# A change to a kernel

A Trainium2 kernel in raw Bass. Each change is traced through the code before it is run; then its result is given, and at the end why.

## The inputs

From the reference program:

~~~python
kernel_name = 'mk_adaln_d1_jaxref_r4_3edea1'
~~~

The reference program's inputs, by name, type and shape:

~~~text
L0_attn_x: float32 [8, 1024, 256]
L0_attn_Wq: float32 [256, 256]
L0_attn_bq: float32 [256]
L0_attn_Wk: float32 [256, 256]
L0_attn_bk: float32 [256]
L0_attn_Wv: float32 [256, 256]
L0_attn_bv: float32 [256]
L0_attn_Wp: float32 [256, 256]
L0_attn_bp: float32 [256]
L0_ffn_wqkv: float32 [2, 256, 1536]
L0_ffn_q_scale: float32 [2, 64]
L0_ffn_k_scale: float32 [2, 64]
L0_ffn_wo: float32 [2, 512, 256]
L0_ffn_ln_g: float32 [2, 256]
L0_ffn_ln_b: float32 [2, 256]
L0_ffn_w1: float32 [2, 256, 1364]
L0_ffn_b1: float32 [2, 1364]
L0_ffn_w2: float32 [2, 682, 256]
L0_ffn_b2: float32 [2, 256]
L0_c: float32 [8, 256]
L0_wmod: float32 [256, 1536]
~~~

## The kernel

This version passes the check below. Parts that the changes do not touch are left out, as marked.

~~~python
from contextlib import ExitStack
import numpy as np
import concourse.bass as bass
from concourse import mybir
F32 = mybir.dt.float32
F32R = mybir.dt.float32r
BF16 = mybir.dt.bfloat16
I32 = mybir.dt.int32
ALU = mybir.AluOpType
ACT = mybir.ActivationFunctionType
AX = mybir.AxisListType
P = 128
B, T, C = 8, 1024, 256
TB = T // P
CK = C // P
# ... lines 16 to 49 left out
    def __init__(self, nc, ctx):
        self.nc, self.ctx, self.all, self.signals = nc, ctx, [], []
# ... lines 52 to 54 left out
def prime(nc, signals):
    with nc.Block() as block:
# ... lines 57 to 82 stand in the diff
    def before(self, i, n):
        return self.at(i, n - self.per)
class Chain(Signal):
    def start(self, eng, i):
        self.eng, self.i, self.seen = eng, i, 0
# ... lines 88 to 99 left out
    chain.step(eng.scalar_tensor_tensor(out=tmp, in0=tmp, scalar=-0.5, in1=v, op0=ALU.mult, op1=ALU.mult))
    return eng.scalar_tensor_tensor(out=y, in0=tmp, scalar=1.5, in1=y, op0=ALU.add, op1=ALU.mult)
# ... lines 102 to 119 left out
        exp_done = sems.enter_context(nc.semaphore("m_exp_done"))
# ... lines 121 to 125 left out
        stored = sems.enter_context(nc.semaphore("m_stored"))
# ... lines 127 to 202 left out
MATRICES = (0, CK, 1, CK + 1)
# ... lines 204 to 223 left out
    closing = [x for g, n in later_groups for x in step_fills(g, n, 0, "closing")]
# ... lines 225 to 227 left out
ORDERS = fill_orders()
SLOT_OF = {what: n % NSLOT for n, (what, _) in enumerate(ORDERS["body"])}
# ... lines 230 to 232 left out
    for what, _ in sorted(ORDERS["body"], key=lambda x: groups_first(x[0]) if x[0][0] in "su" else (0, ())):
# ... lines 234 to 237 left out
COUNT_OF, FILLS_OF = fill_counts()
def fills_before():
    before = {}
    for mode, order in ORDERS.items():
        last = {} if mode == "lead" else {SLOT_OF[what]: (what, at - 1) for what, at in ORDERS["body"]}
        for what, at in order:
# ... lines 244 to 246 left out
FILL_BEFORE = fills_before()
# ... lines 248 to 251 left out
        sig = lambda name, per, by=1: Signal(sems, nc, name, per, by)
        plain = lambda name: sems.enter_context(nc.semaphore(name))
# ... lines 254 to 283 left out
        e_t = sb("a_e_t", [P, 2, 4, 512])
# ... lines 285 to 295 left out
        const_made = plain("a_const_made")
        hi_split = plain("a_w_hi_split")
        lo_split = plain("a_w_lo_split")
# ... lines 299 to 309 left out
        full = {key: sig(f"a_{key[0]}_full{key[1]}", n) for key, n in FILLS_OF.items()}
        read = {key: sig(f"a_{key[0]}_read{key[1]}", n) for key, n in FILLS_OF.items()}
# ... lines 312 to 330 left out
        gated = sig("a_gated", 4)
# ... lines 332 to 340 left out
        f_stored = sig("a_f_stored", 1, 16)
# ... lines 342 to 366 left out
        rows_of = lambda dram, i: dram[i].rearrange("(t p) c -> p t c", p=P)
# ... lines 368 to 646 left out
                def read_of(what, a):
                    _, _, back, k = slot_of(what)
                    pe.wait_ge(back.sem, back.at(a, k + 1))
# ... lines 650 to 740 left out
                def meet_values(g, n, a):
                    half, s = STEPS1[n]
                    lo = max(512 * half, P * s) - 512 * half
                    for pair in range(2):
                        read_of(("s", g, n, pair), a)
                    if g == 0 and s % 2 == 0 and s >= 4 * half:
                        read_of(("v", s // 2), a)
                    if s == 0:
                        pe.wait_ge(out_read.sem, out_read.at(a, 2 * g + half))
                    for h in range(4):
                        mm = pe.matmul(outp[32 * h:32 * h + VW, lo:512], v_t[:, s, 4 * g + h, :],
                                       e_t[:, (g * NSTEP + n) % 2, h, 0:512 - lo],
                                       start=(s == 0), stop=(s == 4 * half + 3))
                    mm.then_inc(values_met.sem, 1)
# ... lines 755 to 1009 left out
NWIN = T // WIN
PAIRS = H2 // 2
NPP = NWIN * PAIRS
INNER = H2 * D2
HID = C * 4 * 2 // 3
HK = -(-HID // P)
# ... lines 1016 to 1019 left out
UNIT = 2
UT = UNIT * WIN
NU = NWIN // UNIT
FIRST = -6
TURN_LAG = 3
MEET_LAG = TURN_LAG + 1
OUT_LAG = MEET_LAG + 1
E_RING = TURN_LAG + 1
# ... lines 1028 to 1031 left out
    return [(0, w), (1, w - 1)] if w % K_RING == 0 else [(0, w - 1), (1, w)]
# ... lines 1033 to 1040 stand in the diff
    freqs = np.arange(T, dtype=f)[:, None] * (f(1.0) / f(10000.0) ** (half / f(D2)))[None, :]
# ... lines 1042 to 1045 left out
    rows = np.stack([cos * scale, sin * scale, cos / scale, sin / scale]).astype(f)
# ... lines 1047 to 1071 stand in the diff
        if pp % PAIRS == PAIRS - 1 and 0 <= (pp + 1) // PAIRS < NWIN:
            slots["t"].append(("kT", (pp + 1) // PAIRS))
# ... lines 1074 to 1078 left out
        for piece, u, m in sorted(MLP_AT.get(pp, ()), key=lambda x: x[0] == "hT"):
# ... lines 1080 to 1084 left out
        if 0 <= pp - MEET_LAG < NPP and (pp - MEET_LAG) % PAIRS == 0:
            slots["ot"].append(("oT", (pp - MEET_LAG) // PAIRS))
        if 0 <= pp - OUT_LAG < NPP and (pp - OUT_LAG) % PAIRS == PAIRS - 1:
# ... lines 1088 to 1093 stand in the diff
                final):
# ... lines 1095 to 1101 stand in the diff
        wo_p = part("wo", [P, PAIRS, C])
# ... lines 1103 to 1113 left out
        fl = sb("fl", [P, TB, C])
        fr = sb("fr", [P, TB, C])
        x1_l = sb("x1_l", [P, UNIT, C]) if final else None
        hs = sb("hs", [P, TB, P])
# ... lines 1118 to 1132 left out
        total = sb("total", [P, NPP, 2])
        share = sb("share", [P, NPP, 2])
        e = sb("e", [P, E_RING, 2, 2 * WIN])
        e_t = sb("e_t", [P, 2, 4, WIN])
        o_p = part("o", [P, PAIRS, WIN])
# ... lines 1138 to 1144 left out
        h_t = part("h_t", [P, CK, UT])
# ... lines 1146 to 1150 left out
        full = {n: sig(f"full_{n}", sum(1 for f in fills if f[0] != "oT")) for n, fills in FILLS.items()}
        read = {n: sig(f"read_{n}", len(fills)) for n, fills in FILLS.items()}
        const_made = plain("const_made")
        stage_zero = plain("stage_zero")
        raw_loaded = [plain(f"raw_loaded{n}") for n in range(7)]
        hi_split = plain("hi_split")
        lo_split = plain("lo_split")
# ... lines 1158 to 1163 stand in the diff
        f_hi = sig("f_hi", 4)
# ... lines 1165 to 1172 left out
        rotated = sig("rotated", NWIN)
# ... lines 1174 to 1184 stand in the diff
        h_lo = sig("h_lo", NU)
        gelu_done = sig("gelu_done", HK * NU)
        multiplied = sig("multiplied", 2 * NU)
        hid_hi = sig("hid_hi", 2 * NU)
        hid_lo = sig("hid_lo", 2 * NU)
        b2_added = sig("b2_added", NU)
        gated = sig("gated", NU)
        finished = sig("finished", NU)
        f_stored = [sig(f"f_stored{u}", 1, 16) for u in range(NU)]
# ... lines 1194 to 1197 left out
        def loop(eng, body):
            if turns == 1:
                body(0)
            else:
                with eng.Fori(0, turns) as i:
                    body(i)
# ... lines 1204 to 1209 stand in the diff
        w1_raw = [x[:, 0:2 * HPAD].rearrange("p (a n) -> p a n", a=2) for x in (fr_flat, ag_flat)]
# ... lines 1211 to 1214 left out
        pieces = [(wqkv_raw[n], wqkv_p[0][:, n, :], wqkv_p[1][:, n, :]) for n in range(CK)]
        pieces += [(w1_raw[n], w1_p[0][:, n, :, :], w1_p[1][:, n, :, :]) for n in range(CK)]
        pieces += [(w2_tail, w2_p[0][:, HK - 1, :], w2_p[1][:, HK - 1, :]),
                   (wo_raw, wo_p[0][:, :, :], wo_p[1][:, :, :]),
                   (w2_raw, w2_p[0][:, 0:HK - 1, :], w2_p[1][:, 0:HK - 1, :])]
        W1_PIECE, TAIL_PIECE = CK, 2 * CK
# ... lines 1221 to 1227 stand in the diff
                sp.dma_start(wqkv_raw[n], wqkv[n * P:(n + 1) * P, :]).then_inc(raw_loaded[n], 16)
            for u in range(NU // 2):
                sp.dma_start(fl[:, blocks_of(u), :], rows_of(f_in, 0, u)).then_inc(f_loaded[u // 2].sem, 16)
# ... lines 1231 to 1237 left out
            sp.dma_start(w2_tail[0:HLAST, :], w2[(HK - 1) * P:HID, :]).then_inc(raw_loaded[TAIL_PIECE], 16)
            sp.dma_start(wo_raw, wo.rearrange("(k p) c -> p k c", p=P)).then_inc(raw_loaded[TAIL_PIECE + 1], 16)
            sp.dma_start(w2_raw, w2[0:(HK - 1) * P, :].rearrange("(k p) c -> p k c", p=P))\
              .then_inc(raw_loaded[TAIL_PIECE + 2], 16)
# ... lines 1242 to 1249 stand in the diff
                for a in range(2):
# ... lines 1251 to 1253 left out
                                 .rearrange("(p m) -> p m", m=1)).then_inc(small_loaded, 16)
# ... lines 1255 to 1297 stand in the diff
                pool.memset(raw[:, :, HID:HPAD], 0.0).then_inc(stage_zero, 1)
            pool.memset(fr[:, TB - UNIT:TB, :], 0.0).then_inc(stage_zero, 1)
            pool.memset(hs[:, :, :], 0.0).then_inc(stage_zero, 1)
# ... lines 1301 to 1308 left out
            pool.affine_select(out=ident[:, :], in_=ident[:, :], compare_op=ALU.not_equal, fill=1.0, base=0,
                               pattern=[[-1, P]], channel_multiplier=1).then_inc(const_made, 1)
            m = mask[:, :, :].rearrange("p a (b n) -> p (a b) n", b=2)
            pool.affine_select(out=m[:, 0:4:3, :], in_=m[:, 0:4:3, :], compare_op=ALU.is_ge, fill=MASKED,
                               base=0, pattern=[[0, 2], [1, WIN]], channel_multiplier=-1).then_inc(const_made, 1)
# ... lines 1314 to 1319 stand in the diff
# ... lines 1320 to 1327 left out
            def body(i, closing=False):
# ... lines 1329 to 1333 left out
                def scale_k(w):
                    pool.wait_ge(summed_parts.sem, summed_parts.at(i, 2 * w + 2))
                    pool.wait_ge(inv_done.sem, inv_done.at(i, w + 1))
# ... lines 1337 to 1345 stand in the diff
                def piece_of_mlp(piece, u, m):
# ... lines 1347 to 1354 left out
# ... lines 1355 to 1361 stand in the diff
                        name, n, _ = FILL_AT[(piece, u, m)]
# ... lines 1363 to 1375 stand in the diff
                        if 0 <= pp - 1 < NPP:
# ... lines 1377 to 1383 left out
        def _(act):
# ... lines 1385 to 1387 left out
            act.wait_ge(const_made, n_const - 1)
# ... lines 1389 to 1397 stand in the diff
                    if what == "v":
                        if w >= 3:
                            act.wait_ge(pairs_met.sem, pairs_met.at(i, PAIRS * (w - 1)))
# ... lines 1401 to 1423 left out
                def exponentials(pp):
# ... lines 1425 to 1431 left out
                    ins.then_inc(exp_done.sem, 1)
                def inverse_root(done, k, seeded, out, src, log):
# ... lines 1434 to 1444 stand in the diff
                    if piece == "moments":
                        inverse_root(var_done, u + 2, rstd_seeded, rstd[:, :], var[:, :], var_log[:, :])
                    elif piece == "hT":
                        act.wait_ge(h_ready.sem, h_ready.at(i, 2 * (u + 2)))
                        act.activation(h_t[0][:, :, :], h_scaled[:, :, :], ACT.Copy).then_inc(h_hi.sem, 1)
# ... lines 1450 to 1456 stand in the diff
                        if m == HK - 1:
                            act.preload_act_table_set("natural_log_exp_and_others")
# ... lines 1459 to 1467 stand in the diff
                            for c in range(CK):
                                src, _ = wait_full(("fT", half, c))
                                act.activation(turned[0][:, c, 1 + 512 * half:513 + 512 * half], src[:, :], ACT.Copy)\
                                    .then_inc(f_hi.sem, 1)
# ... lines 1472 to 1477 stand in the diff
# ... lines 1478 to 1499 left out
                    for x in pieces_at(pp, closing):
                        if x[0] != "moments":
# ... lines 1502 to 1512 stand in the diff
                eng.activation(dst, src, ACT.Copy).then_inc(read[name].sem, 1)
            loop(act, body)
        @block.tensor
        def _(pe):
            pe.wait_ge(const_made, n_const - 1)
            def body(i, closing=False):
                def fill(what):
# ... lines 1520 to 1528 stand in the diff
                    return mm
                def turn_f(half):
                    pe.wait_ge(f_loaded[half].sem, f_loaded[half].at(i, 2))
# ... lines 1532 to 1560 left out
                def scores(pp):
# ... lines 1562 to 1566 left out
                    for j, (a, b) in enumerate(((0, 0), (1, 0), (0, 1))):
                        for hh, (slot, done) in enumerate(to):
                            rows = slice(D2 * hh, D2 * (hh + 1))
                            mm = pe.matmul(slot[:, lo:2 * WIN], q_p[a][rows, w % 2, p, :],
                                           k_p[b][rows, p, key_slots(w), :],
# ... lines 1572 to 1579 stand in the diff
                            at = (2 * hh + b) * WIN
# ... lines 1581 to 1592 stand in the diff
                            mm = pe.matmul(bank["ot"][D2 * hh:D2 * (hh + 1), p * WIN:(p + 1) * WIN],
# ... lines 1594 to 1601 stand in the diff
                                   p == 0, p == PAIRS - 1)
                    mm.then_inc(done, 1)
                def piece_of_mlp(piece, u, m):
                    if piece == "hT":
                        pe.wait_ge(normed.sem, normed.at(i, u + 2))
                        slot, done = fill((piece, u, m))
                        for c in range(CK):
                            for t in range(UNIT):
                                at = c * UT + t * P
# ... lines 1611 to 1618 stand in the diff
# ... lines 1619 to 1622 left out
                    elif piece == "w2":
                        slot, done = fill((piece, u, m))
# ... lines 1625 to 1640 stand in the diff
# ... lines 1641 to 1651 left out
                        if pp % PAIRS == 3 and 0 <= (pp + 1) // PAIRS < NWIN:
# ... lines 1653 to 1658 stand in the diff
        @block.vector
        def _(dve):
            for n, (raw, hi, lo) in enumerate(pieces):
                dve.wait_ge(hi_split, n + 1)
                dve.tensor_tensor(lo, raw, hi.bitcast(F32), ALU.subtract).then_inc(lo_split, 1)
            dve.wait_ge(const_made, n_const - 1)
# ... lines 1665 to 1673 stand in the diff
# ... lines 1674 to 1701 left out
                        dve.wait_ge(full["et"].sem, full["et"].at(i, k + 1))
# ... lines 1703 to 1719 left out
                def key_lo(w):
                    src, back = wait_full(("kT", w))
                    dve.wait_ge(k_hi.sem, k_hi.at(i, w + 1))
# ... lines 1723 to 1730 stand in the diff
                    if pp >= 2:
                        dve.wait_ge(pairs_met.sem, pairs_met.at(i, pp - 1))
                    lo = 1 if pp < PAIRS else 0
                    dve.tensor_copy(e_t[:, pp % 2, :, :].rearrange("p (h b) t -> p h b t", h=2)[:, :, lo:, :],
                                    src[:, :].rearrange("p (h b t) -> p h b t", h=2, b=2)[:, :, lo:, :])\
                        .then_inc(back, 1)
                def split_f(half):
                    for c in range(CK):
                        dve.wait_ge(f_hi.sem, f_hi.at(i, CK * half + c + 1))
                        name, _, _ = FILL_AT[("fT", half, c)]
# ... lines 1741 to 1762 stand in the diff
# ... lines 1763 to 1777 left out
                def piece_of_mlp(piece, u, m):
# ... lines 1779 to 1782 left out
                    elif piece == "hT":
                        src, back = wait_full((piece, u, m))
# ... lines 1785 to 1788 left out
# ... lines 1789 to 1797 stand in the diff
                            name, n, _ = FILL_AT[(piece, u, m)]
                            dve.wait_ge(read[name].sem, read[name].at(i, n + 1))
                            dve.sem_inc(multiplied.sem, 1)
                    elif piece == "w2":
                        src, back = wait_full((piece, u, m))
# ... lines 1803 to 1809 left out
                def late_pieces(pp):
# ... lines 1811 to 1817 stand in the diff
                        if pp == FIRST:
# ... lines 1819 to 1824 stand in the diff
                            shares(pp - 1)
                        if pp == 0:
                            dve.memset(var_tmp[:, 0:1], 0.0)
                        if 0 <= pp < NPP:
# ... lines 1829 to 1836 stand in the diff
# ... lines 1837 to 1842 left out
                    if not closing:
# ... lines 1844 to 1849 left out
                        if 0 <= pp - OUT_LAG < NPP and (pp - OUT_LAG) % PAIRS == PAIRS - 1:
# ... lines 1851 to 1858 stand in the diff
_INS = (["L0_attn_x", "L0_c", "L0_wmod"] + ["L0_attn_W" + n for n in "qkvp"] + ["L0_attn_b" + n for n in "qkvp"]
        + ["L0_ffn_" + n for n in ("wqkv", "q_scale", "k_scale", "wo", "ln_g", "ln_b", "w1", "b1", "w2", "b2")])
DEPTH = 2
def stage(nc, program, *args):
    with ExitStack() as ctx:
        sems = Semaphores(nc, ctx)
        program(nc, sems, *args)
        clear(nc, sems.all)
def build(nc, ins, tables, out, turns=B):
# ... lines 1868 to 1879 left out
        final = layer == DEPTH - 1
# ... lines 1881 to 1897 left out
~~~

## The check

Each version is built for the chip and then run in the instruction-level simulator with its race detector on. The run must end, and the outputs must be finite and agree with the reference within bounds. A version can fail by a data race, a semaphore race, a deadlock, NaN or inf, wrong values, a read of memory that it has not written, or a refusal by the build. The simulator fills memory that was never written with NaN and refuses most reads of bytes that still belong to an earlier tile.

## Change 1, to the kernel above

~~~diff
--- before.py
+++ after.py
@@ -57,26 +57,27 @@
         @block.sync
         def _(sp):
             for s in signals[0::NENG]:
-                sp.sem_inc(s.sem, s.at(0, 0))
+                sp.sem_inc(s.sem, s.at(0, -s.carry))
         @block.gpsimd
         def _(pool):
             for s in signals[1::NENG]:
-                pool.sem_inc(s.sem, s.at(0, 0))
+                pool.sem_inc(s.sem, s.at(0, -s.carry))
         @block.scalar
         def _(act):
             for s in signals[2::NENG]:
-                act.sem_inc(s.sem, s.at(0, 0))
+                act.sem_inc(s.sem, s.at(0, -s.carry))
         @block.tensor
         def _(pe):
             for s in signals[3::NENG]:
-                pe.sem_inc(s.sem, s.at(0, 0))
+                pe.sem_inc(s.sem, s.at(0, -s.carry))
         @block.vector
         def _(dve):
             for s in signals[4::NENG]:
-                dve.sem_inc(s.sem, s.at(0, 0))
+                dve.sem_inc(s.sem, s.at(0, -s.carry))
 class Signal:
-    def __init__(self, sems, nc, name, per, by=1):
+    def __init__(self, sems, nc, name, per, by=1, carry=0):
         self.sem, self.per, self.by, self.seen = sems.enter_context(nc.semaphore(name)), per, by, 0
+        self.carry = carry
         sems.signals.append(self)
     def at(self, i, n):
         return i * (self.per * self.by) + ((self.per + n) * self.by + 1)
@@ -1033,8 +1034,10 @@
 def key_slots(w):
     slots = [u % K_RING for _, u in key_blocks(w)]
     return slice(slots[0], slots[-1] + 1, max(slots[-1] - slots[0], 1))
-STEPS = NPP + OUT_LAG
-F_LATER = FIRST + 3
+SPAN = NPP - FIRST
+F_LATER = 2
+def carried(pp):
+    return pp + SPAN if pp + SPAN < NPP + OUT_LAG else None
 def rotary_tables():
     f = np.float32
     half = np.arange(0, D2, 2, dtype=f)
@@ -1047,25 +1050,34 @@
     return np.ascontiguousarray(rows.reshape(4, NWIN, P, D2).transpose(0, 2, 1, 3)).reshape(4, T, D2)
 def plan_mlp():
     plan = {}
-    put = lambda step, *piece: plan.setdefault(step, []).append(piece)
-    for u, s in ((-1, FIRST), (0, 13), (1, 21), (2, 29)):
+    put = lambda step, piece, u, m: plan.setdefault(step if step < NPP else step - SPAN, [])\
+        .append((piece, u if step < NPP else u - NU, m))
+    for u, s in ((-1, 1), (0, 13), (1, 21), (2, 29)):
         put(s, "moments", u, None)
         put(s + 1, "norm", u, None)
         put(s + 2, "hT", u, None)
         for m in range(HK):
             put(s + 3, "ag", u, m)
         put(s + 4, "product", u, None)
-        put(s + 5 + int(u < 0), "w2", u, None)
-    assert max(plan) < STEPS and sum(len(x) for x in plan.values()) == NU * (5 + HK)
+        put(s + 5, "w2", u, None)
+    assert max(plan) < NPP and sum(len(x) for x in plan.values()) == NU * (5 + HK)
     return plan
 MLP_AT = plan_mlp()
 def plan_fills():
     slots = {name: [] for name in ("p", "t", "s0", "s1", "et", "ot", "m0", "m1")}
     n_m = 0
-    for pp in range(FIRST, STEPS):
+    for pp in range(FIRST, NPP):
         if pp in (FIRST, F_LATER):
-            slots["et"].append(("fT", int(pp == F_LATER), 0))
-            slots["ot"].append(("fT", int(pp == F_LATER), 1))
+            for c, name in enumerate(("et", "ot") if pp == F_LATER else ("s0", "s1")):
+                slots[name].append(("fT", int(pp == F_LATER), c))
+        late = carried(pp)
+        if late is not None:
+            if late - TURN_LAG < NPP:
+                slots["et"].append(("et", late - TURN_LAG))
+            if late - MEET_LAG < NPP and (late - MEET_LAG) % PAIRS == 0:
+                slots["ot"].append(("oT", (late - MEET_LAG) // PAIRS))
+            if (late - OUT_LAG) % PAIRS == PAIRS - 1:
+                slots["t"].append(("wo", (late - OUT_LAG) // PAIRS))
         for what, step in (("q", -6), ("k", -5), ("v", 0)):
             if (pp - step) % PAIRS == 0 and 0 <= (pp - step) // PAIRS < NWIN:
                 slots["p"].append((what, (pp - step) // PAIRS))
@@ -1088,6 +1100,7 @@
             slots["t"].append(("wo", (pp - OUT_LAG) // PAIRS))
     return slots
 FILLS = plan_fills()
+LATE_FILLS = {("et", pp) for pp in range(NPP - TURN_LAG, NPP)} | {("oT", NWIN - 1), ("wo", NWIN - 2), ("wo", NWIN - 1)}
 FILL_AT = {f: (name, n, sum(1 for x in fills[:n] if x[0] != "oT"))
            for name, fills in FILLS.items() for n, f in enumerate(fills)}
 def layer_stage(nc, sems, pre, f_in, f_out, tables, wqkv, qs, ks, wo, lg, lb, w1, b1, w2, b2, mod_dram, x1_dram, turns,
@@ -1095,7 +1108,7 @@
     with ExitStack() as ctx:
         sb = lambda name, shape, dt=F32: ctx.enter_context(nc.sbuf_tensor(f"{pre}_{name}", shape, dt))
         ps = lambda name, shape, dt=F32: ctx.enter_context(nc.psum_tensor(f"{pre}_{name}", shape, dt))
-        sig = lambda name, per, by=1: Signal(sems, nc, f"{pre}_{name}", per, by)
+        sig = lambda name, per, by=1, carry=0: Signal(sems, nc, f"{pre}_{name}", per, by, carry)
         plain = lambda name: sems.enter_context(nc.semaphore(f"{pre}_{name}"))
         part = lambda name, shape: [sb(f"{name}_{x}", shape, F32R) for x in ("hi", "lo")]
         wqkv_p = part("wqkv", [P, CK, 3 * INNER])
@@ -1158,6 +1171,7 @@
         small_loaded = plain("small_loaded")
         tab_loaded = plain("tab_loaded")
         tab_made = plain("tab_made")
+        stores_met = plain("stores_met")
         f_loaded = [sig(f"f_loaded{half}", 2, 16) for half in range(2)]
         gate_loaded = sig("gate_loaded", 1, 16)
         x1_loaded = sig("x1_loaded", NU, 16)
@@ -1174,11 +1188,11 @@
         exp_done = sig("exp_done", NPP)
         q_hi = sig("q_hi", NWIN)
         k_hi = sig("k_hi", NWIN)
-        share_done = sig("share_done", NPP)
-        e_done = sig("e_done", NPP)
-        pairs_met = sig("pairs_met", NPP)
-        o_hi = sig("o_hi", NWIN)
-        shifted = sig("shifted", 2 * NWIN - 1, 16)
+        share_done = sig("share_done", NPP, carry=1)
+        e_done = sig("e_done", NPP, carry=1)
+        pairs_met = sig("pairs_met", NPP, carry=MEET_LAG)
+        o_hi = sig("o_hi", NWIN, carry=1)
+        shifted = sig("shifted", 2 * NWIN - 1, 16, carry=3)
         normed = sig("normed", NU)
         h_ready = sig("h_ready", 2 * NU)
         h_hi = sig("h_hi", NU)
@@ -1204,6 +1218,10 @@
             body(turns, closing=True)
         def pieces_at(pp, closing):
             return [x for x in MLP_AT.get(pp, ()) if x[1] < 0 or not closing]
+        def item_at(signal, i, n, ago):
+            return signal.at(i, n - ago * signal.per)
+        def fill_at(signal, i, n, what, ago):
+            return item_at(signal, i, n + 1, ago - int(what in LATE_FILLS))
         sample_before = lambda i, closing: turns - 1 if closing or turns == 1 else (i + (turns - 1)) % turns
         blocks_of = lambda u: slice(UNIT * (u % NU), UNIT * (u % NU) + UNIT)
         rows_of = lambda dram, i, u: dram[i, UT * (u % NU):UT * (u % NU + 1), :].rearrange("(t p) c -> p t c", p=P)
@@ -1221,7 +1239,7 @@
         n_loads = [2 if W1_PIECE <= n < TAIL_PIECE else 1 for n in range(len(pieces))]
         NSMALL = 2 + 4 + 1
         NTAB = 4 + 2
-        n_const = 8 + int(final)
+        n_const = 16 + int(final)
         @block.sync
         def _(sp):
             for n in range(CK):
@@ -1242,8 +1260,10 @@
             for n in range(4):
                 sp.dma_start(tab[:, n // 2, n % 2, :, :], tables[n].rearrange("(p w) d -> p w d", p=P))\
                   .then_inc(tab_loaded, 16)
-            for u in range(NU // 2, NU):
+            for u in range(NU // 2, NU - 1):
                 sp.dma_start(fl[:, blocks_of(u), :], rows_of(f_in, 0, u)).then_inc(f_loaded[u // 2].sem, 16)
+            if final:
+                sp.dma_start(x1_l[:, :, :], rows_of(x1_dram, turns - 1, -2)).then_inc(x1_loaded.sem, 16)
             with nc.allow_non_contiguous_dma(reason="vectors that go one value to a partition"):
                 sp.dma_start(ln_g[:, :], lg.rearrange("(k p) -> p k", p=P)).then_inc(small_loaded, 16)
                 sp.dma_start(ln_b[:, :], lb.rearrange("(k p) -> p k", p=P)).then_inc(small_loaded, 16)
@@ -1255,43 +1275,48 @@
             sp.dma_start(b2_r[:, 0, :], b2.partition_broadcast(P)).then_inc(small_loaded, 16)
             def body(i, closing=False):
                 before = sample_before(i, closing)
-                if final:
-                    sp.wait_ge(finished.sem, finished.before(i, NU))
-                    sp.dma_start(x1_l[:, :, :], rows_of(x1_dram, before, -1)).then_inc(x1_loaded.sem, 16)
-                for pp in range(FIRST, STEPS):
-                    if not closing and 0 <= pp - OUT_LAG < NPP and (pp - OUT_LAG) % PAIRS == PAIRS - 1:
+                def shift(w, ago):
+                    _, n, _ = FILL_AT[("wo", w)]
+                    sp.wait_ge(read["t"].sem, fill_at(read["t"], i, n, ("wo", w), ago))
+                    sp.dma_start(hs[1:P, w, :], fr[0:P - 1, w, P:C]).then_inc(shifted.sem, 16)
+                    if w + 1 < NWIN:
+                        sp.dma_start(hs[0:1, w + 1, :], fr[P - 1:P, w, P:C]).then_inc(shifted.sem, 16)
+                def load_unit(u, sample):
+                    sp.dma_start(fl[:, blocks_of(u), :], rows_of(f_in, sample, u)).then_inc(f_loaded[u // 2].sem, 16)
+                for pp in range(FIRST, NPP):
+                    late = carried(pp)
+                    if late is not None and (late - OUT_LAG) % PAIRS == PAIRS - 1:
+                        shift((late - OUT_LAG) // PAIRS, 1)
+                        if late == NPP + OUT_LAG - 1 and not closing:
+                            load_unit(NU - 1, i)
+                    if not closing and 0 <= pp - OUT_LAG and (pp - OUT_LAG) % PAIRS == PAIRS - 1:
                         w = (pp - OUT_LAG) // PAIRS
-                        _, n, _ = FILL_AT[("wo", w)]
-                        sp.wait_ge(read["t"].sem, read["t"].at(i, n + 1))
-                        sp.dma_start(hs[1:P, w, :], fr[0:P - 1, w, P:C]).then_inc(shifted.sem, 16)
-                        if w + 1 < NWIN:
-                            sp.dma_start(hs[0:1, w + 1, :], fr[P - 1:P, w, P:C]).then_inc(shifted.sem, 16)
+                        shift(w, 0)
                         if w % UNIT == UNIT - 1:
-                            u = w // UNIT
-                            nxt = 0 if turns == 1 else (i + 1) % turns
-                            sp.dma_start(fl[:, blocks_of(u), :], rows_of(f_in, nxt, u))\
-                              .then_inc(f_loaded[u // 2].sem, 16)
+                            load_unit(w // UNIT, 0 if turns == 1 else (i + 1) % turns)
                     for piece, u, m in pieces_at(pp, closing):
                         if piece != "w2":
                             continue
                         name, n, _ = FILL_AT[(piece, u, m)]
                         if final:
-                            sp.wait_ge(finished.sem, finished.at(i, u + 2))
+                            sp.wait_ge(finished.sem, finished.at(i, u + 3))
                         else:
                             sp.wait_ge(read[name].sem, read[name].at(i, n + 1))
+                            sp.sem_inc(stores_met, 1)
                         sp.dma_start(rows_of(f_out, before if u < 0 else i, u), fr[:, blocks_of(u), :])\
                           .then_inc(f_stored[u % NU].sem, 16)
-                        if final and not closing:
+                        if final and u == -2:
+                            sp.dma_start(x1_l[:, :, :], rows_of(x1_dram, before, -1)).then_inc(x1_loaded.sem, 16)
+                        elif final and not closing:
                             if u == -1:
                                 sp.dma_start(gate_r[:, 0, :], mod_dram[i, NMOD - 1, :].partition_broadcast(P))\
                                   .then_inc(gate_loaded.sem, 16)
-                            if u + 1 < NU - 1:
-                                sp.dma_start(x1_l[:, :, :], rows_of(x1_dram, i, u + 1)).then_inc(x1_loaded.sem, 16)
+                            sp.dma_start(x1_l[:, :, :], rows_of(x1_dram, i, u + 1)).then_inc(x1_loaded.sem, 16)
             loop(sp, body)
             for u in range(NU):
-                sp.wait_ge(f_stored[u].sem, f_stored[u].at(turns, int(u == NU - 1)))
+                sp.wait_ge(f_stored[u].sem, f_stored[u].at(turns, int(u >= NU - 2)))
             for half in range(2):
-                sp.wait_ge(f_loaded[half].sem, f_loaded[half].at(turns, 2))
+                sp.wait_ge(f_loaded[half].sem, f_loaded[half].at(turns, 2 - half))
         @block.gpsimd
         def _(pool):
             for raw in w1_raw:
@@ -1314,6 +1339,12 @@
             pool.affine_select(out=m[:, 1:3, :], in_=m[:, 1:3, :], compare_op=ALU.is_ge,
                                fill=MASKED, base=0, pattern=[[0, 2], [-1, WIN]], channel_multiplier=1)\
                 .then_inc(const_made, 1)
+            pool.memset(e[:, E_RING - 1, :, :], 0.0).then_inc(const_made, 1)
+            pool.memset(total[:, :, :], 1.0).then_inc(const_made, 1)
+            pool.memset(e_t[:, :, :, :], 0.0).then_inc(const_made, 1)
+            pool.memset(fl[:, TB - UNIT:TB, :], 0.0).then_inc(const_made, 1)
+            for x in o_p + h_t:
+                pool.memset(x[:, :, :].bitcast(F32), 0.0).then_inc(const_made, 1)
             pool.wait_ge(tab_loaded, 16 * NTAB)
             for a in range(2):
                 scales = qk_scale[:, a, :].rearrange("p (r d) -> p r d", r=2)
@@ -1337,9 +1368,9 @@
                     pool.tensor_tensor(qk_rot[:, 1, :, :], qk_rot[:, 1, :, :],
                                        inv[:, w, H2:2 * H2].unsqueeze(2).broadcast_to([P, H2, D2]), ALU.mult)\
                         .then_inc(rotated.sem, 1)
-                def share_out(pp):
+                def share_out(pp, ago=0):
                     lo = WIN if pp < PAIRS else 0
-                    pool.wait_ge(share_done.sem, share_done.at(i, pp + 1))
+                    pool.wait_ge(share_done.sem, item_at(share_done, i, pp + 1, ago))
                     weights = e[:, pp % E_RING, :, lo:]
                     pool.tensor_tensor(weights, weights, share[:, pp, :].unsqueeze(2)
                                        .broadcast_to([P, 2, 2 * WIN - lo]), ALU.mult).then_inc(e_done.sem, 1)
@@ -1355,7 +1386,7 @@
                     elif piece == "product":
                         for half in range(2):
                             ms = slice(HK // 2 * half, HK // 2 * (half + 1))
-                            pool.wait_ge(hid_hi.sem, hid_hi.at(i, 2 * (u + 1) + half + 1))
+                            pool.wait_ge(hid_hi.sem, hid_hi.at(i, 2 * (u + 2) + half + 1))
                             pool.tensor_tensor(hid_p[1][:, ms, :], ag[:, ms, 0, :], hid_p[0][:, ms, :].bitcast(F32),
                                                ALU.subtract).then_inc(hid_lo.sem, 1)
                     elif piece == "w2" and final:
@@ -1363,13 +1394,15 @@
                         pool.wait_ge(read[name].sem, read[name].at(i, n + 1))
                         if u >= 0:
                             pool.wait_ge(gate_loaded.sem, gate_loaded.at(i, 1))
-                        pool.wait_ge(x1_loaded.sem, x1_loaded.at(i, u + 2))
+                        pool.wait_ge(x1_loaded.sem, x1_loaded.at(i, u + 3))
                         rows = fr[:, blocks_of(u), :]
                         pool.tensor_tensor(rows, rows, gate_r[:, :, :].broadcast_to([P, UNIT, C]), ALU.mult)\
                             .then_inc(gated.sem, 1)
-                        pool.wait_ge(gated.sem, gated.at(i, u + 2))
+                        pool.wait_ge(gated.sem, gated.at(i, u + 3))
                         pool.tensor_tensor(rows, rows, x1_l[:, :, :], ALU.add).then_inc(finished.sem, 1)
-                for pp in range(FIRST, STEPS):
+                for pp in range(FIRST, NPP):
+                    if carried(pp) == NPP:
+                        share_out(NPP - 1, ago=1)
                     if not closing:
                         if pp % PAIRS == 1 and (pp + 3) // PAIRS < NWIN:
                             rotate((pp + 3) // PAIRS)
@@ -1389,9 +1422,9 @@
             act.preload_act_table_set("natural_log_exp_and_others")
             def body(i, closing=False):
                 act_steps.start(act, i)
-                def wait_full(what):
+                def wait_full(what, ago=0):
                     name, n, k = FILL_AT[what]
-                    act.wait_ge(full[name].sem, full[name].at(i, k + 1))
+                    act.wait_ge(full[name].sem, fill_at(full[name], i, k, what, ago))
                     return bank[name], read[name].sem
                 def take_projected(what, w):
                     src, back = wait_full((what, w))
@@ -1434,11 +1467,10 @@
                     act.wait_ge(done.sem, done.at(i, k))
                     act_steps.step(act.activation(log, src, ACT.Ln))
                     act.activation(out, log, ACT.Exp, scale=-0.5).then_inc(seeded.sem, 1)
-                def values_hi(w):
-                    act.wait_ge(pairs_met.sem, pairs_met.at(i, PAIRS * (w + 1)))
+                def values_hi(w, ago=0):
+                    act.wait_ge(pairs_met.sem, item_at(pairs_met, i, PAIRS * (w + 1), ago))
                     if w:
-                        _, _, k = FILL_AT[("wo", w - 1)]
-                        act.wait_ge(full["t"].sem, full["t"].at(i, k + 1))
+                        wait_full(("wo", w - 1), ago)
                     act.activation(o_p[0][:, :, :].rearrange("p a t -> p (a t)"), bank["ot"][:, :], ACT.Copy)\
                         .then_inc(o_hi.sem, 1)
                 def piece_of_mlp(piece, u, m):
@@ -1450,7 +1482,7 @@
                     elif piece == "ag":
                         if m == 0:
                             act.preload_act_table(ACT.Gelu)
-                            act.wait_ge(multiplied.sem, multiplied.at(i, 2 * (u + 1)))
+                            act.wait_ge(multiplied.sem, multiplied.at(i, 2 * (u + 2)))
                         src, _ = wait_full((piece, u, m))
                         act.activation(ag[:, m, 1, :], src[:, UT:2 * UT], ACT.Gelu, bias=b1_c[:, 1, m:m + 1])\
                             .then_inc(gelu_done.sem, 1)
@@ -1459,9 +1491,10 @@
                     elif piece == "product":
                         for half in range(2):
                             ms = slice(HK // 2 * half, HK // 2 * (half + 1))
-                            act.wait_ge(multiplied.sem, multiplied.at(i, 2 * (u + 1) + half + 1))
+                            act.wait_ge(multiplied.sem, multiplied.at(i, 2 * (u + 2) + half + 1))
                             act.activation(hid_p[0][:, ms, :], ag[:, ms, 0, :], ACT.Copy).then_inc(hid_hi.sem, 1)
-                for pp in range(FIRST, STEPS):
+                for pp in range(FIRST, NPP):
+                    late = carried(pp)
                     if not closing:
                         if pp in (FIRST, F_LATER):
                             half = int(pp == F_LATER)
@@ -1472,6 +1505,12 @@
                         if pp == FIRST:
                             act.wait_ge(lo_split, len(pieces))
                             act.wait_ge(small_loaded, 16 * NSMALL)
+                    if late is not None:
+                        if late - TURN_LAG < NPP:
+                            take_turned(act, i, late - TURN_LAG, ago=1)
+                        if (late - MEET_LAG) % PAIRS == PAIRS - 1:
+                            values_hi((late - MEET_LAG) // PAIRS, ago=1)
+                    if not closing:
                         if pp % PAIRS == 2 and (pp + 6) // PAIRS < NWIN:
                             take_projected("q", (pp + 6) // PAIRS)
                         if pp % PAIRS == 3 and (pp + 5) // PAIRS < NWIN:
@@ -1502,11 +1541,11 @@
                             piece_of_mlp(*x)
                 if not closing:
                     act_steps.end()
-            def take_turned(eng, i, pp):
+            def take_turned(eng, i, pp, ago=0):
                 name, n, k = FILL_AT[("et", pp)]
-                eng.wait_ge(full[name].sem, full[name].at(i, k + 1))
+                eng.wait_ge(full[name].sem, fill_at(full[name], i, k, ("et", pp), ago))
                 if pp >= 2:
-                    eng.wait_ge(pairs_met.sem, pairs_met.at(i, pp - 1))
+                    eng.wait_ge(pairs_met.sem, item_at(pairs_met, i, pp - 1, ago))
                 lo = 1 if pp < PAIRS else 0
                 dst = e_t[:, pp % 2, :, :].rearrange("p (h b) t -> p h b t", h=2)[:, :, lo:, :]
                 src = bank[name][:, :].rearrange("p (h b t) -> p h b t", h=2, b=2)[:, :, lo:, :]
@@ -1520,9 +1559,9 @@
                     name, n, _ = FILL_AT[what]
                     pe.wait_ge(read[name].sem, read[name].at(i, n))
                     return bank[name], full[name].sem
-                def read_of(what):
+                def read_of(what, ago=0):
                     name, n, _ = FILL_AT[what]
-                    pe.wait_ge(read[name].sem, read[name].at(i, n + 1))
+                    pe.wait_ge(read[name].sem, fill_at(read[name], i, n, what, ago))
                 def three(out, lhs, rhs, first, last):
                     for j, (a, b) in enumerate(((0, 0), (0, 1), (1, 0))):
                         mm = pe.matmul(out, lhs(a), rhs(b), start=(first and j == 0), stop=(last and j == 2))
@@ -1572,8 +1611,8 @@
                                            start=(j == 0), stop=(j == 2))
                             if j == 2:
                                 mm.then_inc(done, 1)
-                def turn_weights(pp):
-                    pe.wait_ge(e_done.sem, e_done.at(i, pp + 1))
+                def turn_weights(pp, ago=0):
+                    pe.wait_ge(e_done.sem, item_at(e_done, i, pp + 1, ago))
                     slot, done = fill(("et", pp))
                     for hh in range(2):
                         for b in range(1 if pp < PAIRS else 0, 2):
@@ -1581,12 +1620,12 @@
                             mm = pe.transpose(slot[:, at:at + WIN], e[:, pp % E_RING, hh, b * WIN:(b + 1) * WIN],
                                               ident[:, :])
                     mm.then_inc(done, 1)
-                def meet_values(pp):
+                def meet_values(pp, ago=0):
                     w, p = pp // PAIRS, pp % PAIRS
-                    read_of(("et", pp))
+                    read_of(("et", pp), ago)
                     if p == 0:
                         slot, _ = fill(("oT", w))
-                        read_of(("v", w))
+                        read_of(("v", w), ago)
                     first = 1 if w == 0 else 0
                     for hh in range(2):
                         for b, u in key_blocks(w):
@@ -1594,8 +1633,8 @@
                                            v[:, u % 3, 2 * p + hh, :], e_t[:, pp % 2, 2 * hh + b, :],
                                            start=(b == first), stop=(b == 1))
                     mm.then_inc(pairs_met.sem, 1)
-                def project_out(w):
-                    read_of(("oT", w))
+                def project_out(w, ago=0):
+                    read_of(("oT", w), ago)
                     slot, done = fill(("wo", w))
                     for p in range(PAIRS):
                         mm = three(slot[:, 0:C], lambda a: o_p[a][:, p, :], lambda b: wo_p[b][:, p, :],
@@ -1611,8 +1650,6 @@
                                 mm = pe.transpose(slot[:, at:at + P], hn[:, t, c * P:(c + 1) * P], ident[:, :])
                         mm.then_inc(done, 1)
                     elif piece == "ag":
-                        if u < 0 and m == 0:
-                            pe.wait_ge(lo_split, len(pieces))
                         pe.wait_ge(h_lo.sem, h_lo.at(i, u + 2))
                         slot, done = fill((piece, u, m))
                         for a in range(2):
@@ -1625,16 +1662,25 @@
                         for t in range(UNIT):
                             for m in range(HK):
                                 if t == 0 and m % (HK // 2) == 0:
-                                    pe.wait_ge(hid_lo.sem, hid_lo.at(i, 2 * (u + 1) + m // (HK // 2) + 1))
+                                    pe.wait_ge(hid_lo.sem, hid_lo.at(i, 2 * (u + 2) + m // (HK // 2) + 1))
                                 mm = three(slot[:, t * C:(t + 1) * C], lambda a: hid_p[a][:, m, t * P:(t + 1) * P],
                                            lambda b: w2_p[b][:, m, :], m == 0, m == HK - 1)
                         mm.then_inc(done, 1)
-                for pp in range(FIRST, STEPS):
+                for pp in range(FIRST, NPP):
+                    late = carried(pp)
                     if not closing:
                         if pp in (FIRST, F_LATER):
                             turn_f(int(pp == F_LATER))
                         if pp == FIRST:
                             pe.wait_ge(lo_split, CK)
+                    if late is not None:
+                        if late - TURN_LAG < NPP:
+                            turn_weights(late - TURN_LAG, ago=1)
+                        if late - MEET_LAG < NPP:
+                            meet_values(late - MEET_LAG, ago=1)
+                        if late == NPP + OUT_LAG - 1:
+                            project_out(NWIN - 1, ago=1)
+                    if not closing:
                         if pp % PAIRS == 2 and (pp + 6) // PAIRS < NWIN:
                             project("q", (pp + 6) // PAIRS)
                         if pp % PAIRS == 3 and (pp + 5) // PAIRS < NWIN:
@@ -1653,6 +1699,9 @@
                             turn_qk("kT", (pp + 1) // PAIRS)
                         if 0 <= pp - OUT_LAG < NPP and (pp - OUT_LAG) % PAIRS == PAIRS - 1:
                             project_out((pp - OUT_LAG) // PAIRS)
+                    if late == NPP:
+                        pe.wait_ge(lo_split, len(pieces))
+                        project_out(NWIN - 2, ago=1)
                     for x in sorted(pieces_at(pp, closing), key=lambda x: x[0] == "hT"):
                         piece_of_mlp(*x)
             loop(pe, body)
@@ -1665,9 +1714,9 @@
             def body(i, closing=False):
                 dve_steps.start(dve, i)
                 step = dve_steps.step
-                def wait_full(what):
+                def wait_full(what, ago=0):
                     name, n, k = FILL_AT[what]
-                    dve.wait_ge(full[name].sem, full[name].at(i, k + 1))
+                    dve.wait_ge(full[name].sem, fill_at(full[name], i, k, what, ago))
                     return bank[name], read[name].sem
                 def sum_squares(w):
                     dve.wait_ge(squared.sem, squared.at(i, w + 1))
@@ -1723,8 +1772,8 @@
                     hi, lo = (x[:, :, w % K_RING, :] for x in k_p)
                     dve.tensor_tensor(lo, src[:, :].rearrange("p (a t) -> p a t", a=PAIRS), hi.bitcast(F32),
                                       ALU.subtract).then_inc(back, 1)
-                def shares(pp):
-                    dve.wait_ge(exp_done.sem, exp_done.at(i, pp + 1))
+                def shares(pp, ago=0):
+                    dve.wait_ge(exp_done.sem, item_at(exp_done, i, pp + 1, ago))
                     dve.reciprocal(share[:, pp, :], total[:, pp, :]).then_inc(share_done.sem, 1)
                 def take_turned(pp):
                     src, back = wait_full(("et", pp))
@@ -1741,22 +1790,22 @@
                         cols = slice(1 + 512 * half, 513 + 512 * half)
                         dve.tensor_tensor(turned[1][:, c, cols], bank[name][:, :], turned[0][:, c, cols].bitcast(F32),
                                           ALU.subtract).then_inc(read[name].sem, 1)
-                def values_lo(w):
-                    dve.wait_ge(o_hi.sem, o_hi.at(i, w + 1))
+                def values_lo(w, ago=0):
+                    dve.wait_ge(o_hi.sem, item_at(o_hi, i, w + 1, ago))
                     dve.tensor_tensor(o_p[1][:, :, :].rearrange("p a t -> p (a t)"), bank["ot"][:, :],
                                       o_p[0][:, :, :].rearrange("p a t -> p (a t)").bitcast(F32), ALU.subtract)\
                         .then_inc(read["ot"].sem, 1)
-                def add_attention(w):
-                    src, back = wait_full(("wo", w))
+                def add_attention(w, ago=0):
+                    src, back = wait_full(("wo", w), ago)
                     stored = f_stored[w // UNIT]
-                    dve.wait_ge(stored.sem, stored.at(i, 1) if w // UNIT == NU - 1 else stored.at(i, 0))
+                    dve.wait_ge(stored.sem, stored.at(i, int(w // UNIT == NU - 2)))
                     dve.tensor_tensor(fr[:, w, :], src[:, 0:C], fl[:, w, :], ALU.add).then_inc(back, 1)
                 def moments(u):
                     w = UNIT * (u % NU)
-                    _, n, _ = FILL_AT[("wo", w + UNIT - 1)]
-                    count = lambda signal, n: signal.before(i, n) if u < 0 else signal.at(i, n)
-                    dve.wait_ge(read["t"].sem, count(read["t"], n + 1))
-                    dve.wait_ge(shifted.sem, count(shifted, min(2 * (w + UNIT), 2 * NWIN - 1)))
+                    last = ("wo", w + UNIT - 1)
+                    _, n, _ = FILL_AT[last]
+                    dve.wait_ge(read["t"].sem, fill_at(read["t"], i, n, last, int(u < 0)))
+                    dve.wait_ge(shifted.sem, item_at(shifted, i, min(2 * (w + UNIT), 2 * NWIN - 1), int(u < 0)))
                     for t in range(UNIT):
                         dve.bn_stats(stats[:, t, 0, :], fr[:, w + t, 0:P])
                         ins = dve.bn_stats(stats[:, t, 1, :], hs[:, w + t, :])
@@ -1789,9 +1838,9 @@
                         dve.sem_inc(back, 1)
                     elif piece == "ag":
                         if m == 0:
-                            dve.wait_ge(hid_lo.sem, hid_lo.at(i, 2 * (u + 1)))
+                            dve.wait_ge(hid_lo.sem, hid_lo.at(i, 2 * (u + 2)))
                         src, back = wait_full((piece, u, m))
-                        dve.wait_ge(gelu_done.sem, gelu_done.at(i, HK * (u + 1) + m + 1))
+                        dve.wait_ge(gelu_done.sem, gelu_done.at(i, HK * (u + 2) + m + 1))
                         dve.scalar_tensor_tensor(out=ag[:, m, 0, :], in0=src[:, 0:UT], scalar=b1_c[:, 0, m:m + 1],
                                                  in1=ag[:, m, 1, :], op0=ALU.add, op1=ALU.mult).then_inc(back, 1)
                         if m % (HK // 2) == HK // 2 - 1:
@@ -1811,7 +1860,10 @@
                     for x in pieces_at(pp, closing):
                         if x[0] in ("w2", "moments", "norm", "hT"):
                             piece_of_mlp(*x)
-                for pp in range(FIRST, STEPS):
+                for pp in range(FIRST, NPP):
+                    late = carried(pp)
+                    if late == NPP:
+                        shares(NPP - 1, ago=1)
                     if not closing:
                         if pp in (FIRST, F_LATER):
                             split_f(int(pp == F_LATER))
@@ -1819,6 +1871,12 @@
                             dve.wait_ge(const_made, n_const)
                             dve.wait_ge(tab_made, 4)
                             dve.wait_ge(small_loaded, 16 * NSMALL)
+                    if late is not None:
+                        if (late - MEET_LAG) % PAIRS == PAIRS - 1:
+                            values_lo((late - MEET_LAG) // PAIRS, ago=1)
+                        if (late - OUT_LAG) % PAIRS == PAIRS - 1:
+                            add_attention((late - OUT_LAG) // PAIRS, ago=1)
+                    if not closing:
                         if 0 <= pp < NPP:
                             scores_met(pp)
                         if 0 <= pp - 1 < NPP:
@@ -1829,8 +1887,6 @@
                             row_tops(pp)
                         if pp % PAIRS == 2 and 0 <= (pp + 2) // PAIRS < NWIN:
                             query_lo((pp + 2) // PAIRS)
-                    if pp < 0:
-                        late_pieces(pp)
                     if closing:
                         activated(pp, 0, 3)
                     else:
@@ -1851,8 +1907,7 @@
                             add_attention((pp - OUT_LAG) // PAIRS)
                         if pp % PAIRS == 1 and (pp + 3) // PAIRS < NWIN:
                             inverse_norms((pp + 3) // PAIRS)
-                    if pp >= 0:
-                        late_pieces(pp)
+                    late_pieces(pp)
                 if not closing:
                     dve_steps.end()
             loop(dve, body)
~~~

### Trace

1. Inventory of the diff.
- `prime` and `Signal`: the primed value becomes `at(0, -carry)`.
- `SPAN`, `F_LATER = 2`, `carried`: these replace the step tail.
- `plan_mlp`: unit 2's `ag`/`product`/`w2` wrap to the next sample as u=-2.
- `plan_fills`, `LATE_FILLS`: late fills of `et`, `ot`, `t`; half 0 of `fT` moves to `s0`/`s1`.
- Signals: carries 1, 1, 4, 1, 3, and the new `stores_met`.
- `item_at`, `fill_at`; `n_const` goes 8 to 16.
- SP: loads of `fl` unit 3 and `x1_l`, the shifts, the stores, the end waits.
- Pool: eight new memsets on `const_made`, and `share_out(31)` late.
- ACT, PE, DVE: late work in steps -6..-2, with MLP counts shifted by one unit.

2. Sizes. MLP starts 8 steps apart for two windows give PAIRS=4. With NWIN=8, NPP=32 and SPAN=38. `carried` gives 32..36 for pp=-6..-2 and None from -1 on. HID=682, HK=6, NU=4.

3. Carries. `share_done` and `e_done` miss only pair 31, and `shares(31)` and `share_out(31)` run at pp=-6. `pairs_met` is primed 4 short, and `meet_values(28..31)` supplies four at pp=-6..-3. `values_hi(7)` at pp=-3 waits for `at(i, 0)`. `shifted`: window 6 issues two DMAs and window 7 one, so 3 matches. `o_hi` misses one. All agree.

4. MLP counts. u=2 has moments at 29, norm at 30 and hT at 31. Then u=-2 has ag at -6, product at -5 and w2 at -4. PE's `h_lo.at(i, u + 2)` is `at(i, 0)`, all four `hT` units of the previous trip. `hid_hi`, `multiplied` and `gelu_done` now start from u+2=0. The order -2, -1, 0, 1 gives counts 1..4 in `finished`. These close.

5. Fill order. On `t`, `wo` 6 is first, at -6, and `wo` 7 comes at -2. PE calls `project_out(7)` ahead of the ordinary block, matching the plan's append order. On `et`, items 29, 30, 31 come at -6..-4 and `fT` at 2. On `ot`, `oT` 7 comes at -6 and `fT` at 2, before `oT` 0 at 4. In closing, the late fills occupy the lowest indices, so skipping later ones leaves no hole. The slot choice for MLP fills is in left-out lines.

6. Does `moments(-1)` read the right window 7? `wo` 7 is in LATE_FILLS, so `fill_at(..., 1)` becomes ago 0 at pp=1, after the fill at -2. `shifted` item 15 with ago 1 is `at(i, 0)`, met after three late shifts. Good.

7. `fl` unit 3. `load_unit(NU - 1, i)` at pp=-2 follows `shift(7, 1)`, whose wait on `read["t"]` covers `add_attention(7)` and, by DVE order, window 6. `f_loaded[1]` starts at 33, gains 16 from the initial unit 2 and 16 in the body, and reaches 65 = `at(0, 2)`. The end wait `at(turns, 1)` matches one unpaired unit 2 load.

8. `f_stored`. Unit 2 is stored at -4 of the same sample, so windows 4 and 5 wait `at(i, 1)`. Unit 3 is stored at 6, so late windows 6 and 7 wait `at(i, 0)`. The end expects one extra for units 2 and 3, which closing supplies.

9. `x1_l`. The initial load is unit -2; `w2` -2 loads -1, -1 loads 0, 0 loads 1, and 1 loads unit 2, used by the next u=-2. Pool waits `at(i, u + 3)`. SP reloads only after `finished`. Closes.

10. Reuse of `o_p`. `values_hi(0)` skips the `wo` wait, but its `pairs_met` wait needs matmuls that PE issues after `project_out(7)`. MATMULs start and complete in program order, by the Trainium skill's TensorE page, so the old read is over.

11. First trip, carried reads of unproduced data. `e` slot 3, `total`, `e_t`, `fl`, `o_p` and `h_t` get memsets. `meet_values(28)` also reads `v` slots 0 and 1, and `turn_weights(29)` reads `e` slot 1. What fills these on the first trip (perhaps the weight staging) is in left-out lines, so it stays open.

12. Who orders the memsets before their readers? `n_const = 16` counts old 8 plus `e`, `total`, `e_t`, `fl`, two `o_p`, two `h_t`. The last printed increment is now the memset of `h_t[1]`; before it was the mask select. PE still has `pe.wait_ge(const_made, n_const - 1)`, which passes at 15 of 16 (16 of 17 when final), before the last increment is known complete.

13. Does PE read `h_t[1]` on the first trip? At pp=-6, `piece_of_mlp("ag", -2, 0)` waits `h_lo.at(0, 0)`, met by priming. Its `fill` is the first of its slot if MLP fills have their own banks, so `read` is met by priming too. The ag matmuls take both parts of `h_t`; the loop body is left out, but the split scheme multiplies by the lo part.

14. Is there an indirect order? `lo_split` comes from DVE before any DVE wait on `const_made`. The q projection needs `split_f(0)`, which sits after DVE's `n_const - 1` wait and before `dve.wait_ge(const_made, n_const)`. ACT also waits only `n_const - 1`. `e_done` for pair 29 and `pairs_met` are primed. No printed edge carries Pool's last memset to PE's first `ag`, if that memset is the one of `h_t[1]`. By time, the memset probably finishes long before, since weight loads come between. DVE's `n_const - 1` wait probably executes when the count is already full, so a detector that credits all observed increments could accept it.

15. The other memsets: `o_p[1]` is covered, as are `e_t`, `total` and `fl`. DVE's later uses follow its full wait. Only `h_t[1]` would lie outside the thresholds, if it is the last increment.

16. `stores_met` has no printed waiter, and its increment follows SP's own wait. No count depends on it.

17. Weighing. The sample-to-sample counts close. The weak place is `n_const - 1`: if the memset of `h_t[1]` is the last increment, PE's first `ag` reads `h_t[1]` while its Pool memset is ordered by no printed wait. The forecast is a data race on that buffer, with real doubt over how strictly the detector credits increments already seen.

Verdict before the run: it fails with a data race (chance of passing: 46 in 100).

### Result

The version passed the check. It also gave the right result on a Trainium2 chip.

## Why change 1 passed

A near version read memory that it had not written, or went out of bounds:

~~~text
RuntimeError: Attempt to read data for sbuf tensor b0_o_hi (id: 95) accessed memory that's potentially conflicting with
  - a_v_t (line 250, 
~~~

From that version to this one (the hunks that bear on the fault; 3 others are left out):

~~~diff
--- before.py
+++ after.py
@@ -58,24 +58,25 @@
         def _(sp):
             for s in signals[0::NENG]:
-                sp.sem_inc(s.sem, s.at(0, 0))
+                sp.sem_inc(s.sem, s.at(0, -s.carry))
         @block.gpsimd
         def _(pool):
             for s in signals[1::NENG]:
-                pool.sem_inc(s.sem, s.at(0, 0))
+                pool.sem_inc(s.sem, s.at(0, -s.carry))
         @block.scalar
         def _(act):
             for s in signals[2::NENG]:
-                act.sem_inc(s.sem, s.at(0, 0))
+                act.sem_inc(s.sem, s.at(0, -s.carry))
         @block.tensor
         def _(pe):
             for s in signals[3::NENG]:
-                pe.sem_inc(s.sem, s.at(0, 0))
+                pe.sem_inc(s.sem, s.at(0, -s.carry))
         @block.vector
         def _(dve):
             for s in signals[4::NENG]:
-                dve.sem_inc(s.sem, s.at(0, 0))
+                dve.sem_inc(s.sem, s.at(0, -s.carry))
 class Signal:
-    def __init__(self, sems, nc, name, per, by=1):
+    def __init__(self, sems, nc, name, per, by=1, carry=0):
         self.sem, self.per, self.by, self.seen = sems.enter_context(nc.semaphore(name)), per, by, 0
+        self.carry = carry
         sems.signals.append(self)
     def at(self, i, n):
@@ -1187,9 +1189,9 @@
         q_hi = sig("q_hi", NWIN)
         k_hi = sig("k_hi", NWIN)
-        share_done = sig("share_done", NPP)
-        e_done = sig("e_done", NPP)
-        pairs_met = sig("pairs_met", NPP)
-        o_hi = sig("o_hi", NWIN)
-        shifted = sig("shifted", 2 * NWIN - 1, 16)
+        share_done = sig("share_done", NPP, carry=1)
+        e_done = sig("e_done", NPP, carry=1)
+        pairs_met = sig("pairs_met", NPP, carry=MEET_LAG)
+        o_hi = sig("o_hi", NWIN, carry=1)
+        shifted = sig("shifted", 2 * NWIN - 1, 16, carry=3)
         normed = sig("normed", NU)
         h_ready = sig("h_ready", 2 * NU)
@@ -1238,5 +1240,5 @@
         NSMALL = 2 + 4 + 1
         NTAB = 4 + 2
-        n_const = 14 + int(final)
+        n_const = 16 + int(final)
         @block.sync
         def _(sp):
@@ -1341,5 +1344,5 @@
             pool.memset(e_t[:, :, :, :], 0.0).then_inc(const_made, 1)
             pool.memset(fl[:, TB - UNIT:TB, :], 0.0).then_inc(const_made, 1)
-            for x in h_t:
+            for x in o_p + h_t:
                 pool.memset(x[:, :, :].bitcast(F32), 0.0).then_inc(const_made, 1)
             pool.wait_ge(tab_loaded, 16 * NTAB)
~~~

The riskiest new access is the first late projection. On the first sample, `project_out(NWIN - 2, ago=1)` reads both parts of `o_p` before any `values_hi` or `values_lo` has produced window 6. Its wait, `read_of(("oT", w), ago)`, is met by priming. The line that keeps it right is `for x in o_p + h_t:` with its memset.

In the non-final layer, the increments run: old constants 7, then `e`, `total`, `e_t`, `fl`, `o_p` (12, 13), `h_t` (14, 15) and last the memset of `hs[0:1, 0, :]` (16). PE's `n_const - 1` wait is 15, so both `o_p` fills are complete.

The near version had `for x in h_t:` and `n_const = 14`. Its message names a read of `b0_o_hi` over bytes of `a_v_t`, likely by this projection. It also lacked the carries, so `values_lo(7)` could pass its `o_hi` wait before ACT wrote; the message does not name the reader. With `carry=1`, that wait needs the late ACT copy.

The deciding rule comes from the check's text and the message: the simulator refuses most reads of bytes of an earlier tile before they are rewritten.

The trace in hindsight. Step 14 went wrong: "No printed edge carries Pool's last memset to PE's first `ag`" became the forecast. PE's threshold really is 15 of 16, but of `lo_split` the step examined only where DVE's increments stand. It did not follow that count back through `hi_split`. PE takes `pe.wait_ge(lo_split, len(pieces))` before its first `ag`, and `lo_split` depends on `hi_split`, whose incrementing instructions are not printed. The absence of an order was therefore unproved. The run reported no race: by the count above, PE's `n_const - 1` wait proves both `h_t` memsets complete.

Step 15 had the decisive line, that `o_p[1]` lies inside the threshold, but gave it one clause. Step 10 treated only reuse of `o_p`. Neither linked the memset to `project_out(6)`, whose wait is met by priming on the first sample. That link is printed. The second suspicion, in step 11, was left open; no fault there was reported.

To carry over. When work is carried into the next loop trip, list each buffer that the first trip reads under a primed wait, and check that an initial write, counted within the reader's threshold, covers it. Before calling a late initial write unordered, follow every later wait of the reader back to its producers.
